# A change to a kernel

A Trainium2 kernel in raw Bass. Each change is traced through the code before it is run; then its result is given, and at the end why.

## The inputs

The reference program's inputs, by name, type and shape:

~~~text
L0_attn_x: float32 [8, 512, 256]
L0_attn_Wq: float32 [256, 1024]
L0_attn_Wk: float32 [256, 256]
L0_attn_Wv: float32 [256, 256]
L0_attn_Wo: float32 [1024, 256]
L0_ffn_Wq: float32 [256, 256]
L0_ffn_bq: float32 [256]
L0_ffn_Wk: float32 [256, 256]
L0_ffn_bk: float32 [256]
L0_ffn_Wv: float32 [256, 256]
L0_ffn_bv: float32 [256]
L0_ffn_Wo: float32 [256, 256]
L0_ffn_bo: float32 [256]
L0_ffn_router_w: float32 [256, 1]
L0_ffn_router_b: float32 [1]
L0_ffn_W1: float32 [4, 256, 1024]
L0_ffn_b1: float32 [4, 1024]
L0_ffn_W2: float32 [4, 1024, 256]
L0_ffn_b2: float32 [4, 256]
L0_ffn_ln1_g: float32 [256]
L0_ffn_ln1_b: float32 [256]
L0_ffn_ln2_g: float32 [256]
L0_ffn_ln2_b: float32 [256]
~~~

## The kernel

This version passes the check below. Parts that the changes do not touch are left out, as marked.

~~~python
from contextlib import ExitStack
import concourse.bass as bass
from concourse import mybir
F32 = mybir.dt.float32
F32R = mybir.dt.float32r
BF16 = mybir.dt.bfloat16
I32 = mybir.dt.int32
ALU = mybir.AluOpType
ACT = mybir.ActivationFunctionType
AX = mybir.AxisListType
P = 128
B = 8
S = 512
D = 256
TT = S // P
KC = D // P
H = 16
EPS = 1e-5
HD = 64
# ... lines 20 to 25 left out
FF = 1024
NE = 4
TOK = 256
TILES = (B * S - NE) // TOK + NE
class Signal:
    def __init__(self, ctx, nc, name, per, credit=0, step=1):
        self.sem = ctx.enter_context(nc.semaphore(name))
        self.per, self.credit, self.step = per, credit, step
    def at(self, b, n):
        return b * (self.per * self.step) + (self.credit + n + 1) * self.step
    def grant(self, eng):
        eng.sem_inc(self.sem, self.credit * self.step)
class LayerNorm:
    def __init__(self, nc, ctx, name, count=TT, turns=1):
        def sb(what, shape):
            return ctx.enter_context(nc.sbuf_tensor(f"{name}_{what}", shape, F32))
        self.nc, self.count = nc, count
        self.stats, self.aggr = sb("stats", [P, count, 6]), sb("aggr", [P, count, 2])
        self.var_eps, self.rstd, self.power = (sb(what, [P, count]) for what in ("var_eps", "rstd", "power"))
        self.stats_done = Signal(ctx, nc, f"{name}_stats_done", count * turns)
        self.aggr_done = Signal(ctx, nc, f"{name}_aggr_done", count * turns)
        self.var_done = Signal(ctx, nc, f"{name}_var_done", turns)
        self.rstd_done = Signal(ctx, nc, f"{name}_rstd_done", turns)
        self.passed = ctx.enter_context(nc.semaphore(f"{name}_passed"))
        self.power_set = ctx.enter_context(nc.semaphore(f"{name}_power_set"))
# ... lines 51 to 57 left out
    def statistics(self, dve, b, src, turn=0):
        for t in range(self.count):
            self.nc.vector.bn_stats(self.stats[:, t, :], src[:, t, :]).then_inc(self.stats_done.sem, 1)
        for t in range(self.count):
            dve.wait_ge(self.stats_done.sem, self.stats_done.at(b, self.count * turn + t))
            dve.sem_inc(self.passed, 1)
# ... lines 64 to 67 left out
    def apply(self, dve, b, src, dst, applied, turn=0):
        dve.wait_ge(self.rstd_done.sem, self.rstd_done.at(b, turn))
        for t in range(self.count):
            self.nc.vector.tensor_scalar(dst[:, t, :], src[:, t, :], self.aggr[:, t, 0:1], self.rstd[:, t:t + 1],
                                         ALU.subtract, ALU.mult).then_inc(applied.sem, 1)
def rotary_attention_phase(nc, x, Wq, Wk, Wv, Wo, rope, slopes, slope_parts, key_rows, ident, place, sorted_z,
# ... lines 74 to 111 left out
    with ExitStack() as ctx:
        def sb(name, shape, dt=F32):
            return ctx.enter_context(nc.sbuf_tensor("a_" + name, shape, dt))
        def ps(name, shape):
            return ctx.enter_context(nc.psum_tensor("a_" + name, shape, F32))
        def sig(name, per, credit=0, step=1):
            return Signal(ctx, nc, "a_" + name, per, credit, step)
# ... lines 119 to 123 left out
        idn = sb("idn", [P, P])
# ... lines 125 to 155 left out
        staged = ctx.enter_context(nc.semaphore("a_staged"))
        loads = ctx.enter_context(nc.semaphore("a_loads"))
        wo_in = ctx.enter_context(nc.semaphore("a_wo_in"))
        slopes_set = ctx.enter_context(nc.semaphore("a_slopes_set"))
        rows_made = ctx.enter_context(nc.semaphore("a_rows_made"))
        alibi_made = ctx.enter_context(nc.semaphore("a_alibi_made"))
        passed = ctx.enter_context(nc.semaphore("a_passed"))
        ones_made = ctx.enter_context(nc.semaphore("a_ones_made"))
# ... lines 164 to 203 left out
        rows = x.rearrange("b (t p) d -> b p t d", p=P)
# ... lines 205 to 209 left out
        block = ctx.enter_context(nc.Block())
        @block.sync
        def _(sp):
            stored.grant(sp)
            sp.dma_start(xn[:, :, :], rows[0]).then_inc(x_in.sem, 16)
            sp.dma_start(idn[:, :], ident).then_inc(staged, 16)
            sp.dma_start(positions, key_rows[1].partition_broadcast(P)).then_inc(staged, 16)
            sp.dma_start(slope_cols, slopes.partition_broadcast(P)).then_inc(staged, 16)
            sp.dma_start(part_cols, slope_parts.partition_broadcast(P)).then_inc(staged, 16)
            sp.dma_start(const_rows, key_rows).then_inc(staged, 16)
            sp.dma_start(wkv[:, :, 0:KV * HD], Wk.rearrange("(c p) n -> p c n", p=P)).then_inc(loads, 16)
            sp.dma_start(wkv[:, :, KV * HD:], Wv.rearrange("(c p) n -> p c n", p=P)).then_inc(loads, 16)
            sp.dma_start(rope_t[:, :, :, :].rearrange("p k t n -> p (k t) n"),
                         rope.rearrange("k (t p) n -> p (k t) n", p=P)).then_inc(loads, 16)
            sp.dma_start(wq[:, :, :], Wq.rearrange("(c p) n -> p c n", p=P)).then_inc(loads, 16)
            heads = Wo.rearrange("(q e a d) n -> e a d q n", e=GRP, a=2, d=HALF)
            for e in range(GRP):
                for a in range(2):
                    sp.dma_start(wo[e * HALF:(e + 1) * HALF, :, a, :], heads[e, a]).then_inc(wo_in, 16)
            def batch(b, more):
                if more:
                    sp.wait_ge(xnT_ps.sem, xnT_ps.at(b, KC - 1))
                    sp.dma_start(xn[:, :, :], rows[b + 1]).then_inc(x_in.sem, 16)
                sp.wait_ge(stored.sem, stored.at(b, -1))
                sp.dma_start(acc[:, :, :], rows[b]).then_inc(res_in.sem, 16)
                sp.wait_ge(acc_done.sem, acc_done.at(b, 1))
                sp.dma_start(out_rows[b], acc[:, :, :]).then_inc(stored.sem, 16)
            passes(sp, batch)
            sp.wait_ge(stored.sem, stored.at(B - 1, 0))
        @block.gpsimd
        def _(pool):
# ... lines 241 to 258 left out
            def gather_fed(b):
                pool.wait_ge(fed_added.sem, fed_added.at(b, -1))
                pool.sem_inc(passed, 1)
                nc.gpsimd.tensor_copy(rows_of[:, :], place[:, bass.ds(b * TT, TT)]).then_inc(rows_known.sem, 1)
                pool.wait_ge(rows_known.sem, rows_known.at(b, 0))
                pool.sem_inc(passed, 1)
# ... lines 265 to 323 left out
        def _(act):
# ... lines 325 to 328 left out
            for g in range(KV):
                nc.scalar.copy(kB[HD:XR, g, :], const_rows).then_inc(rows_made, 1)
            act.wait_ge(rows_made, KV)
            def take_xnT(b):
                for c in range(KC):
                    act.wait_ge(xnT_ps.sem, xnT_ps.at(b, c))
                    nc.scalar.copy(xnT[:, c, :], psR[:, c, :]).then_inc(xnT_sb.sem, 1)
            def high_part(b, n):
                t, i, w = rotated(n)
                if i is None:
                    act.wait_ge(rot_half.sem, rot_half.at(b, n))
                    nc.scalar.copy(v[:, t, :], psS[:, n % 3, KV * HD:]).then_inc(v_done.sem, 1)
                act.wait_ge(rot_sum.sem, rot_sum.at(b, n))
                src = rot[:, n % 2, 0:w].rearrange("p (h d) -> p h d", d=HD)
                if i is None:
                    high = k_tok[:, t, :, 1:3, :]
                    src = src.unsqueeze(2).to_broadcast([P, KV, 2, HD])
                else:
                    high = q_tok[:, t, i * 8:i * 8 + 8, HD:2 * HD]
                nc.scalar.copy(high.bitcast(F32R), src).then_inc(hi_done.sem, 1)
            def take(b, kind, n):
                if kind == "K":
                    act.wait_ge(kT_ps.sem, kT_ps.at(b, 2 * n))
                    nc.scalar.copy(kA[:, n, :], psR[:, bank_of(kind, n), :]).then_inc(kA_done.sem, 1)
                elif kind == "L":
                    act.wait_ge(kT_ps.sem, kT_ps.at(b, 2 * n + 1))
                    nc.scalar.copy(kB[0:HD, n, :], psR[0:HD, bank_of(kind, n), :]).then_inc(kB_done.sem, 1)
                elif kind == "A":
                    act.wait_ge(qAT_ps.sem, qAT_ps.at(b, n))
                    nc.scalar.copy(qA[:, n % RG, :], psR[:, bank_of(kind, n), :]).then_inc(qA_done.sem, 1)
                elif kind == "B":
                    act.wait_ge(qBT_ps.sem, qBT_ps.at(b, n))
                    nc.scalar.copy(qB[:, n % RG, :], psR[0:XR, bank_of(kind, n), :]).then_inc(qB_done.sem, 1)
            def take_output(b, quad):
                act.wait_ge(pv_done.sem, pv_done.at(b, TT * quad + TT - 1))
                nc.scalar.copy(oT[:, quad, :, :], psO[:, :, :]).then_inc(o_taken.sem, 1)
            def take_sums(b, quad):
                act.wait_ge(sums_ps.sem, sums_ps.at(b, quad))
                act.wait_ge(rden_done.sem, rden_done.at(b, quad - 1))
                nc.scalar.copy(den[:, :], psD[:, :]).then_inc(den_taken.sem, 1)
# ... lines 369 to 402 left out
        def _(dve):
# ... lines 404 to 422 left out
            def low_part(b, n):
# ... lines 424 to 426 left out
                if i is None:
                    low, high = k_tok[:, t, :, 0, :], k_tok[:, t, :, 1, :]
                else:
                    hs = slice(i * 8, i * 8 + 8)
                    low, high = q_tok[:, t, hs, 0:HD], q_tok[:, t, hs, HD:2 * HD]
                nc.vector.tensor_tensor(low, src, high, ALU.subtract).then_inc(lo_done.sem, 1)
            def take_max(b, m):
# ... lines 434 to 436 left out
                dve.sem_inc(passed, 1)
# ... lines 438 to 496 left out
        def _(pe):
# ... lines 498 to 511 left out
            def project(b, n):
                t, i, w = rotated(n)
                if n == 0:
                    pe.wait_ge(xnT_sb.sem, xnT_sb.at(b, KC - 1))
# ... lines 516 to 620 left out
            def batch(b, more):
# ... lines 622 to 634 left out
                for part in range(2):
                    weigh(b, QUADS - 1, TT - 1, part)
# ... lines 637 to 640 left out
                    for n in range(2 * QUADS * TT):
                        project_output(b, n)
# ... lines 643 to 649 stand in the diff
    MQ = 2 * MP
    UQ = 8
# ... lines 652 to 654 left out
    with ExitStack() as ctx:
        def sb(name, shape, dt=F32):
            return ctx.enter_context(nc.sbuf_tensor("f_" + name, shape, dt))
        def ps(name, shape):
            return ctx.enter_context(nc.psum_tensor("f_" + name, shape, F32))
        def sig(name, per, credit=0, step=1):
            return Signal(ctx, nc, "f_" + name, per, credit, step)
        wqk = sb("wqk", [P, KC, 2 * D])
        wv = sb("wv", [P, KC, D])
        wo = sb("wo", [P, QUADS, D])
        bqk = sb("bqk", [P, 2 * D])
        bv, bo, g1, b1 = (sb(n, [P, D]) for n in ("bv", "bo", "g1", "b1"))
        idn = sb("idn", [P, P])
# ... lines 668 to 671 left out
        xnT = sb("xnT", [P, KC, S])
# ... lines 673 to 679 left out
        probs = sb("probs", [P, 8, 2, S])
        sums = sb("sums", [P, S])
# ... lines 682 to 687 stand in the diff
        loads = ctx.enter_context(nc.semaphore("f_loads"))
        wo_in = ctx.enter_context(nc.semaphore("f_wo_in"))
        zeroed = ctx.enter_context(nc.semaphore("f_zeroed"))
# ... lines 691 to 696 stand in the diff
        xn_done = sig("xn_done", TT)
        xnb_done = sig("xnb_done", 1, credit=1)
        xnT_ps = sig("xnT_ps", KC, credit=1)
        xnT_sb = sig("xnT_sb", KC)
# ... lines 701 to 725 left out
        rows = x.rearrange("b (t p) d -> b p t d", p=P)
# ... lines 727 to 746 left out
        def passes(engine, batch):
            with engine.Fori(0, B - 1) as b:
                batch(b, True)
            batch(B - 1, False)
        block = ctx.enter_context(nc.Block())
        @block.sync
        def _(sp):
            sp.dma_start(xn[:, :, :], rows[0]).then_inc(x_in.sem, 16)
            sp.dma_start(idn[:, :], ident).then_inc(loads, 16)
            sp.dma_start(wqk[:, :, 0:D], w["Wq"].rearrange("(c p) n -> p c n", p=P)).then_inc(loads, 16)
            sp.dma_start(wqk[:, :, D:], w["Wk"].rearrange("(c p) n -> p c n", p=P)).then_inc(loads, 16)
            sp.dma_start(wv[:, :, :], w["Wv"].rearrange("(c p) n -> p c n", p=P)).then_inc(loads, 16)
            sp.dma_start(bqk[:, 0:D], w["bq"].partition_broadcast(P)).then_inc(loads, 16)
            sp.dma_start(bqk[:, D:], w["bk"].partition_broadcast(P)).then_inc(loads, 16)
            for tile, name in ((bv, "bv"), (bo, "bo"), (g1, "ln1_g"), (b1, "ln1_b")):
                sp.dma_start(tile[:, :], w[name].partition_broadcast(P)).then_inc(loads, 16)
            sp.wait_ge(zeroed, ZEROED)
            heads = w["Wo"].rearrange("(q i d) n -> i d q n", i=4, d=FH)
            for i in range(4):
                sp.dma_start(wo[32 * i:32 * i + FH, :, :], heads[i]).then_inc(wo_in, 16)
            sp.dma_start(sorted_x.rearrange("(n p) d -> p n d", p=P),
# ... lines 768 to 773 stand in the diff
                    sp.sem_inc(passed, 1)
                    sp.wait_ge(xnb_done.sem, xnb_done.at(b, 0))
# ... lines 776 to 781 stand in the diff
            norm_done.grant(pool)
            xnb_done.grant(pool)
# ... lines 784 to 792 left out
            def xnb_sum(b):
                pool.wait_ge(r1_done.sem, r1_done.at(b, -1))
                pool.wait_ge(xn_done.sem, xn_done.at(b, TT - 1))
                bias = bo[:, :].unsqueeze(1).to_broadcast([P, TT, D])
                nc.gpsimd.tensor_tensor(xnb[:, :, :], xn[:, :, :], bias, ALU.add).then_inc(xnb_done.sem, 1)
            def low_parts(b, t):
                pool.wait_ge(hi_done.sem, hi_done.at(b, t))
                src = qk[:, t % 2, :].rearrange("p (a h d) -> p a h d", a=2, d=FH)
                nc.gpsimd.tensor_tensor(q_tok[:, t, :, FH:2 * FH], src[:, 0], q_tok[:, t, :, 0:FH], ALU.subtract)
                nc.gpsimd.tensor_tensor(k_tok[:, t, :, 2 * FH:NEG], src[:, 1], k_tok[:, t, :, 0:FH],
                                        ALU.subtract).then_inc(lo_done.sem, 1)
# ... lines 804 to 807 left out
            def reset_maxima(b):
                pool.wait_ge(qS_ps.sem, qS_ps.at(b, -1))
                pool.sem_inc(passed, 1)
                nc.gpsimd.memset(q_tok[:, :, :, NEG], 0.0).then_inc(neg_reset.sem, 1)
            norm0.raise_variance(pool, 0)
            reset_maxima(0)
            pool.wait_ge(loads, LOADS)
# ... lines 815 to 820 stand in the diff
                if more:
                    norm0.raise_variance(pool, b + 1)
# ... lines 823 to 832 left out
                x1_b = x1[:, bass.ds(b * TT, TT), :]
                gain, offset = (g[:, :].unsqueeze(1).to_broadcast([P, TT, D]) for g in (g1, b1))
                pool.sem_inc(passed, 1)
                nc.gpsimd.tensor_tensor(x1_b, r1[:, :, :], gain, ALU.mult).then_inc(gain_done.sem, 1)
                pool.wait_ge(gain_done.sem, gain_done.at(b, 0))
                pool.sem_inc(passed, 1)
                nc.gpsimd.tensor_tensor(x1_b, x1_b, offset, ALU.add).then_inc(x1_done.sem, 1)
            passes(pool, batch)
        @block.scalar
        def _(act):
# ... lines 843 to 848 left out
            def take_xnT(b):
                for c in range(KC):
                    act.wait_ge(xnT_ps.sem, xnT_ps.at(b, c))
                    nc.scalar.copy(xnT[:, c, :], psR[:, c, :]).then_inc(xnT_sb.sem, 1)
            def high_parts(b, t):
# ... lines 854 to 858 left out
                nc.scalar.copy(k_high.bitcast(F32R),
                               src[:, 1].unsqueeze(2).to_broadcast([P, H, 2, FH])).then_inc(hi_done.sem, 1)
            def take_keys(b, p):
                act.wait_ge(kT_ps.sem, kT_ps.at(b, p))
                nc.scalar.copy(kZ[0:FB, 2 * p % 8, :], psR[0:FB, bank_of("keys", p), :])
                nc.scalar.copy(kZ[FB:, (2 * p + 1) % 8, :], psR[FB:, bank_of("keys", p), :]).then_inc(kZ_done.sem, 1)
            def take_queries(b, p):
                act.wait_ge(qM_ps.sem, qM_ps.at(b, p))
                nc.scalar.copy(qM[:, p % 2, :], psR[:, bank_of("queries", p), :]).then_inc(qM_done.sem, 1)
            def take_shifted(b, p):
                act.wait_ge(qS_ps.sem, qS_ps.at(b, p))
                nc.scalar.copy(qS[:, p % 4, :], psR[:, bank_of("shifted", p), :]).then_inc(qS_done.sem, 1)
            take = {"keys": take_keys, "queries": take_queries, "shifted": take_shifted}
            def take_output(b, quad):
                act.wait_ge(pv_done.sem, pv_done.at(b, 2 * quad + 1))
                nc.scalar.copy(oT[:, quad, :], psO[:, :]).then_inc(o_taken.sem, 1)
# ... lines 875 to 907 left out
        def _(dve):
# ... lines 909 to 928 left out
            def invert_sums(b, quad):
                dve.wait_ge(o_taken.sem, o_taken.at(b, quad))
                dve.wait_ge(norm_done.sem, norm_done.at(b, quad - 1))
                dve.sem_inc(passed, 1)
# ... lines 933 to 975 left out
        def _(pe):
# ... lines 977 to 990 left out
            def project(b, n):
                if n == 0:
                    pe.wait_ge(xnT_sb.sem, xnT_sb.at(b, KC - 1))
# ... lines 994 to 1089 left out
            def batch(b, more):
                for quad in range(QUADS):
                    nxt = quad + 1 < QUADS
                    for u in range(UQ):
# ... lines 1094 to 1102 left out
                        if nxt:
                            scores_for_max(b, (quad + 1) * MQ + 2 * u + 1)
                            for kind, p in extras(quad, u):
                                transposes[kind](b, p)
# ... lines 1107 to 1111 left out
                    for n in range(TT * QUADS):
                        project_output(b, n, False)
            prepare(0)
# ... lines 1115 to 1135 stand in the diff
            return ctx.enter_context(nc.sbuf_tensor("r_" + name, shape, dt))
        ones = sb("ones", [P, P])
        weighed = sb("weighed", [P, 2, D])
# ... lines 1139 to 1145 left out
        expert = sb("expert", [P, CT])
        hot = sb("hot", [P, NE, CT])
        total = sb("total", [P, NE * CT])
        upto = sb("upto", [P, NE * CT])
        ahead = sb("ahead", [P, NE * CT])
        count = sb("count", [P, NE])
        count_i = sb("count_i", [P, NE], I32)
        padded_i = sb("padded_i", [P, NE], I32)
        padded = sb("padded", [P, NE])
        end = sb("end", [P, NE])
        shift = sb("shift", [P, NE])
# ... lines 1157 to 1173 stand in the diff
            nc.gpsimd.memset(shift[:, :], 0.0).then_inc(consts, 1)
            pool.wait_ge(placed, 1)
            for c in range(CT):
                nc.gpsimd.indirect_dma_start(
                    out=sorted_x, out_offset=bass.IndirectOffsetOnAxis(ap=place[:, c:c + 1], axis=0),
                    in_=x1[:, c, :], in_offset=None).then_inc(scattered, 16)
# ... lines 1180 to 1185 stand in the diff
            tokens = hot[:, :, :].rearrange("p e c -> p (e c)")
            nc.tensor.matmul(psP[:, :], tri[:, :], tokens, start=True, stop=True)
            nc.tensor.matmul(psT[:, 0:NE * CT], ones[:, :], tokens, start=True, stop=True).then_inc(sums_ps, 1)
        @block.vector
        def _(dve):
# ... lines 1191 to 1195 left out
            dve.wait_ge(preloaded, 64)
            for c in range(CT):
                if c >= 2:
                    dve.wait_ge(dot_done, c - 1)
                nc.vector.tensor_tensor_reduce(out=weighed[:, c % 2, :], in0=x1[:, c, :], in1=rw[:, :], scale=1.0,
# ... lines 1201 to 1203 left out
            link(nc.vector.tensor_scalar(key[:, :], dots[:, :], rb[:, 0:1], None, ALU.add))
# ... lines 1205 to 1210 left out
            for e in range(NE):
                nc.vector.tensor_scalar(hot[:, e, :], expert[:, :], float(e), None, ALU.is_equal).then_inc(hot_done, 1)
            dve.wait_ge(sums_ps, 1)
            dve.wait_ge(consts, 2)
# ... lines 1215 to 1219 left out
            link(nc.vector.tensor_tensor(count[:, 1:NE], ends[:, 1:NE], ends[:, 0:NE - 1], ALU.subtract))
# ... lines 1221 to 1225 left out
            link(nc.vector.tensor_tensor_scan(end[:, :], ones[:, 0:NE], padded[:, :], 0.0, ALU.mult, ALU.add))
            link(nc.vector.tensor_tensor(shift[:, 1:NE], end[:, 0:NE - 1], ends[:, 0:NE - 1], ALU.subtract))
            flat = row[:, :, :].rearrange("p e c -> p (e c)")
            link(nc.vector.tensor_tensor(flat, psP[:, :], ahead[:, :], ALU.add))
            link(nc.vector.tensor_tensor(row[:, :, :], row[:, :, :],
                                         shift[:, :].unsqueeze(2).to_broadcast([P, NE, CT]), ALU.add))
            link(nc.vector.tensor_tensor(row[:, :, :], row[:, :, :], hot[:, :, :], ALU.mult))
            link(nc.vector.tensor_reduce(row_f[:, :], row[:, :, :].rearrange("p e c -> p c e"), AX.X, ALU.add))
            link(nc.vector.tensor_copy(place[:, :], row_f[:, :]))
            link(nc.vector.tensor_scalar(tile_f[:, 0, :], starts[:, :], end[:, 0:1], None, ALU.is_ge))
            link(nc.vector.scalar_tensor_tensor(tile_f[:, 1, :], starts[:, :], end[:, 1:2], tile_f[:, 0, :],
                                                ALU.is_ge, ALU.add))
# ... lines 1238 to 1261 stand in the diff
        r2 = sb("r2", [P, 2, TC, D])
        z = sb("z", [P, 2, TC, D])
        g2, b2_norm = sb("g2", [P, D]), sb("b2_norm", [P, D])
        norm = LayerNorm(nc, ctx, "e_norm", TC, turns=2)
        psX = ctx.enter_context(nc.psum_tensor("e_psX", [P, 2, 512], F32))
        psH = ctx.enter_context(nc.psum_tensor("e_psH", [P, 4, 512], F32))
        psY = ctx.enter_context(nc.psum_tensor("e_psY", [P, 2, 512], F32))
        passed = ctx.enter_context(nc.semaphore("e_passed"))
        passed_sp = ctx.enter_context(nc.semaphore("e_passed_sp"))
        consts_in = ctx.enter_context(nc.semaphore("e_consts_in"))
# ... lines 1272 to 1286 stand in the diff
        r2_done = sig("r2_done", 2, credit=2)
        normed = sig("normed", 2 * TC)
        gain_done = sig("gain_done", 2, credit=2)
        z_done = sig("z_done", 2)
        stored = [sig(f"stored{k}", 1, credit=1, step=16) for k in range(2)]
        x_tiles = sorted_x.rearrange("(i c p) d -> i p c d", p=P, c=TC)
        z_tiles = sorted_z.rearrange("(i c p) d -> i p c d", p=P, c=TC)
# ... lines 1294 to 1301 stand in the diff
            with engine.Fori(0, LOOPED) as i:
                for k in range(2):
                    step(i, k, 2)
            for t in range(2 * LOOPED, TILES):
                step(t // 2, t % 2, min(2, TILES - 1 - t))
        @block.sync
# ... lines 1308 to 1321 stand in the diff
                    weights.load(sp, 2 * (i + 1) + k, k)
                sp.wait_ge(z_done.sem, z_done.at(i, k))
                sp.dma_start(z_tiles[2 * i + k], z[:, k, :, :]).then_inc(stored[k].sem, 16)
            load_rows(0, 0)
            load_rows(0, 1)
            tiles(sp, step)
            last = divmod(TILES - 1, 2)
            sp.wait_ge(stored[last[1]].sem, stored[last[1]].at(last[0], 0))
            sp.wait_ge(stored[1 - last[1]].sem, stored[1 - last[1]].at((TILES - 2) // 2, 0))
# ... lines 1331 to 1382 stand in the diff
                nc.gpsimd.tensor_tensor(z[:, k, :, :], r2[:, k, :, :], g2[:, :].unsqueeze(1).to_broadcast(wide),
                                        ALU.mult).then_inc(gain_done.sem, 1)
# ... lines 1385 to 1391 stand in the diff
            r2_done.grant(dve)
            h_rest.grant(dve)
            def take_rows(i, k):
                i, place = at_place(i, k)
                dve.wait_ge(xT_ps.sem, xT_ps.at(i, place))
                high, low = (x[:, place, :, :].rearrange("p c n -> p (c n)") for x in (xT_high, xT_low))
# ... lines 1398 to 1409 stand in the diff
                    nc.vector.tensor_tensor(bank(h_low, g), bank(h, g), bank(h_high, g),
# ... lines 1411 to 1417 stand in the diff
                nc.vector.tensor_tensor(r2[:, k, :, :], psY[:, k, :].rearrange("p (c n) -> p c n", c=TC),
                                        xo[:, k, :, :], ALU.add).then_inc(r2_done.sem, 1)
                dve.wait_ge(r2_done.sem, r2_done.at(i, k))
# ... lines 1421 to 1431 stand in the diff
                for c in range(KC):
                    for t in range(TC):
# ... lines 1434 to 1448 stand in the diff
                    parts = [(c, w, x) for c in range(KC)
                             for w, x in ((w1_high, xT_high), (w1_high, xT_low), (w1_low, xT_high))]
                    for n, (c, w, x) in enumerate(parts):
                        last = nc.tensor.matmul(psH[:, m // 2, m % 2 * TOK:(m % 2 + 1) * TOK],
                                                w[:, k, c, m * P:(m + 1) * P], x[:, k, c, :],
                                                start=(n == 0), stop=(n == len(parts) - 1))
                    if m % 2:
# ... lines 1456 to 1462 stand in the diff
                    for n, (m, rows, w) in enumerate(parts):
                        if t == 0 and n < 2 * MC and n % 4 == 0:
                            pe.wait_ge(h_split.sem, h_split.at(i, 4 * k + n // 4))
# ... lines 1466 to 1477 stand in the diff
    inv_freq = 1.0 / np.float32(10000.0) ** (np.arange(0, HD, 2, dtype=np.float32) / np.float32(HD))
    angle = (np.arange(S, dtype=np.float32)[:, None] * inv_freq.astype(np.float32)[None, :]).astype(np.float32)
# ... lines 1480 to 1483 left out
    high = (slopes.view(np.uint32) & np.uint32(0xFFFFF000)).view(np.float32)
    pos = np.arange(S, dtype=np.float32)
    return {
        "rope": np.stack([cos * scale, -sin * scale, sin * scale, cos, -sin, sin]),
        "slopes": slopes,
        "slope_parts": np.stack([high, slopes - high], 1),
# ... lines 1490 to 1492 left out
        "ident": np.eye(P, dtype=np.float32),
# ... lines 1494 to 1498 left out
def block_program(nc, ins, consts, out):
    x = ins["L0_attn_x"]
# ... lines 1501 to 1506 stand in the diff
        with ExitStack() as routed:
            def sb(name, shape):
                return routed.enter_context(nc.sbuf_tensor(name, shape, F32))
            x1 = sb("x1", [P, B * TT, D])
            tri, starts, rw, rb = sb("tri", [P, P]), sb("starts", [P, TILES]), sb("rw", [P, D]), sb("rb", [P, 1])
            preloaded = routed.enter_context(nc.semaphore("preloaded"))
            preloads = [(tri[:, :], consts["before"]),
# ... lines 1514 to 1523 stand in the diff
def kernel(**inputs):
    import numpy as np
# ... lines 1526 to 1529 left out
    def argument(name, a):
        a = np.ascontiguousarray(a)
        arrays[f"in_{name}"] = a
        return nc.dram_tensor(f"in_{name}", a.shape, mybir.dt.from_np(a.dtype), kind="ExternalInput").ap()
    ins = {name: argument(name, inputs[name]) for name in _INS}
    consts = {name: argument(name, a) for name, a in shape_constants().items()}
    out = nc.dram_tensor("out_0", (B, S, D), F32, kind="ExternalOutput").ap()
    block_program(nc, ins, consts, out)
    result = run_bass_kernel_spmd(nc, [arrays], core_ids=[0])
    return np.array(result.results[0]["out_0"])
~~~

## The check

Each version is built for the chip and then run in the instruction-level simulator with its race detector on. The run must end, and the outputs must be finite and agree with the reference within bounds. A version can fail by a data race, a semaphore race, a deadlock, NaN or inf, wrong values, a read of memory that it has not written, or a refusal by the build. The simulator fills memory that was never written with NaN and refuses most reads of bytes that still belong to an earlier tile.

## Change 1, to the kernel above

~~~diff
--- before.py
+++ after.py
@@ -643,7 +643,7 @@
             prepare(0)
             pe.wait_ge(wo_in, WO_LOADS)
             passes(pe, batch)
-def plain_attention_phase(nc, x, w, ident, x1, sorted_x, preloads, preloaded):
+def plain_attention_phase(nc, x, w, ident, x1, sorted_x, preloads, preloaded, w1_parts):
     NB = TT + TT // 2
     QUADS = H // 4
     MP = 2 * TT
@@ -682,6 +682,8 @@
         rsum = sb("rsum", [P, S])
         oT = sb("oT", [P, QUADS, S])
         r1 = sb("r1", [P, TT, D])
+        w1_raw = sb("w1_raw", [P, KC, FF])
+        w1_high, w1_low = sb("w1_high", [P, KC, FF], F32R), sb("w1_low", [P, KC, FF], F32R)
         psS = ps("psS", [P, 4, S])
         psR = ps("psR", [P, RING, S])
         psO = ps("psO", [P, S])
@@ -691,6 +693,10 @@
         cleared = ctx.enter_context(nc.semaphore("f_cleared"))
         passed = ctx.enter_context(nc.semaphore("f_passed"))
         scaled = ctx.enter_context(nc.semaphore("f_scaled"))
+        w1_in = ctx.enter_context(nc.semaphore("f_w1_in"))
+        w1_split = ctx.enter_context(nc.semaphore("f_w1_split"))
+        w1_rest = ctx.enter_context(nc.semaphore("f_w1_rest"))
+        w1_stored = ctx.enter_context(nc.semaphore("f_w1_stored"))
         LOADS = 10 * 16
         ZEROED = 7
         x_in = sig("x_in", 1, step=16)
@@ -768,6 +774,16 @@
                          zeros[:, :].unsqueeze(1).to_broadcast([P, TILES * TOK // P, D])).then_inc(cleared, 16)
             for tile, source in preloads:
                 sp.dma_start(tile, source).then_inc(preloaded, 16)
+            def load_w1(e):
+                sp.dma_start(w1_raw[:, :, :], w["W1"][e].rearrange("(c p) n -> p c n", p=P)).then_inc(w1_in, 16)
+            load_w1(0)
+            for e in range(NE):
+                sp.wait_ge(w1_rest, e + 1)
+                for part, tile in enumerate((w1_high, w1_low)):
+                    sp.dma_start(w1_parts[e, part], tile[:, :, :].rearrange("p c n -> p (c n)").bitcast(F32))\
+                        .then_inc(w1_stored, 16)
+                if e + 1 < NE:
+                    load_w1(e + 1)
             def batch(b, more):
                 if more:
                     sp.wait_ge(xnT_ps.sem, xnT_ps.at(b, KC - 1))
@@ -776,6 +792,7 @@
                     sp.dma_start(xn[:, :, :], rows[b + 1]).then_inc(x_in.sem, 16)
             passes(sp, batch)
             sp.wait_ge(cleared, 16)
+            sp.wait_ge(w1_stored, 2 * NE * 16)
         @block.gpsimd
         def _(pool):
             lo_done.grant(pool)
@@ -815,6 +832,14 @@
             xnb_sum(0)
             for t in range(TT):
                 low_parts(0, t)
+            for e in range(NE):
+                pool.wait_ge(w1_in, 16 * (e + 1))
+                if e > 0:
+                    pool.wait_ge(w1_stored, 2 * 16 * e)
+                nc.gpsimd.tensor_copy(w1_high[:, :, :], w1_raw[:, :, :]).then_inc(w1_split, 1)
+                pool.wait_ge(w1_split, e + 1)
+                nc.gpsimd.tensor_tensor(w1_low[:, :, :], w1_raw[:, :, :], w1_high[:, :, :],
+                                        ALU.subtract).then_inc(w1_rest, 1)
             def batch(b, more):
                 for quad in range(1, QUADS):
                     normalize(b, quad - 1)
@@ -1115,21 +1140,23 @@
             pe.wait_ge(wo_in, 4 * 16)
             passes(pe, batch)
 class ExpertWeights:
-    def __init__(self, nc, ctx, W1, b1, W2, b2, tile_expert):
-        def sb(name, shape):
-            return ctx.enter_context(nc.sbuf_tensor("w_" + name, shape, F32))
-        self.nc, self.sources, self.tile_expert = nc, (W1, b1, W2, b2), tile_expert
-        self.w1, self.w2 = sb("w1", [P, 2, KC, FF]), sb("w2", [P, 2, FF // P, D])
-        self.o1_rows, self.o2 = sb("o1_rows", [FF // P, 2, P]), sb("o2", [P, 2, D])
-        self.w_in = [Signal(ctx, nc, f"w_in{k}", 1, step=64) for k in range(2)]
+    def __init__(self, nc, ctx, w1_parts, tile_expert):
+        def sb(name, shape, dt=F32):
+            return ctx.enter_context(nc.sbuf_tensor("w_" + name, shape, dt))
+        self.nc, self.w1_parts, self.tile_expert = nc, w1_parts, tile_expert
+        self.w1_high, self.w1_low = (sb(n, [P, 2, KC, FF], F32R) for n in ("w1_high", "w1_low"))
+        self.w2_high, self.w2_low = (sb(n, [P, NE, FF // P * D], F32R) for n in ("w2_high", "w2_low"))
+        self.o1, self.o2 = sb("o1", [P, NE * FF // P]), sb("o2", [P, NE, D])
+        self.idn = sb("idn", [P, P])
+        self.w_in = [Signal(ctx, nc, f"w_in{k}", 1, step=32) for k in range(2)]
+    def expert(self, engine, tile):
+        return engine.value_load(self.tile_expert[0:1, bass.ds(tile, 1)], min_val=0, max_val=NE - 1)
     def load(self, sp, tile, k):
-        W1, b1, W2, b2 = self.sources
-        e = sp.value_load(self.tile_expert[0:1, bass.ds(tile, 1)], min_val=0, max_val=NE - 1)
-        sp.dma_start(self.w1[:, k, :, :], W1[e].rearrange("(c p) n -> p c n", p=P)).then_inc(self.w_in[k].sem, 16)
-        sp.dma_start(self.w2[:, k, :, :], W2[e].rearrange("(m p) n -> p m n", p=P)).then_inc(self.w_in[k].sem, 16)
-        sp.dma_start(self.o1_rows[:, k, :], b1[e].rearrange("(m p) -> m p", p=P)).then_inc(self.w_in[k].sem, 16)
-        sp.dma_start(self.o2[:, k, :], b2[e].partition_broadcast(P)).then_inc(self.w_in[k].sem, 16)
-def routing_phase(nc, x1, tri, starts, rw, rb, preloaded, place, tile_expert, sorted_x, weights):
+        e = self.expert(sp, tile)
+        for part, high_or_low in enumerate((self.w1_high, self.w1_low)):
+            sp.dma_start(high_or_low[:, k, :, :].rearrange("p c n -> p (c n)").bitcast(F32),
+                         self.w1_parts[e, part]).then_inc(self.w_in[k].sem, 16)
+def routing_phase(nc, x1, tri, starts, rw, rb, preloaded, place, tile_expert, sorted_x, weights, W2, b1, b2, ident):
     CT = B * TT
     with ExitStack() as ctx:
         def sb(name, shape, dt=F32):
@@ -1157,17 +1184,43 @@
         row = sb("row", [P, NE, CT])
         row_f = sb("row_f", [P, CT])
         tile_f = sb("tile_f", [P, 2, TILES])
+        o1_rows = sb("o1_rows", [NE * FF // P, P])
+        w2 = sb("w2", [P, 2, FF // P * D])
         psP = ctx.enter_context(nc.psum_tensor("r_psP", [P, NE * CT], F32))
         psT = ctx.enter_context(nc.psum_tensor("r_psT", [P, 512], F32))
+        psB = ctx.enter_context(nc.psum_tensor("r_psB", [P, 512], F32))
         consts, dot_done, hot_done, sums_ps, chain, placed, scattered = (
             ctx.enter_context(nc.semaphore("r_" + n)) for n in
             ("consts", "dot_done", "hot_done", "sums_ps", "chain", "placed", "scattered"))
+        o1_in, o2_in, w2_in, o1_ps, o1_sb, w2_split, w2_rest = (
+            ctx.enter_context(nc.semaphore("r_" + n)) for n in
+            ("o1_in", "o2_in", "w2_in", "o1_ps", "o1_sb", "w2_split", "w2_rest"))
         block = ctx.enter_context(nc.Block())
         @block.sync
         def _(sp):
+            def load_w2(e):
+                sp.dma_start(w2[:, e % 2, :].rearrange("p (m n) -> p m n", n=D),
+                             W2[e].rearrange("(m p) n -> p m n", p=P)).then_inc(w2_in, 16)
+            sp.dma_start(weights.idn[:, :], ident).then_inc(o1_in, 16)
+            sp.dma_start(o1_rows[:, :], b1.rearrange("e (m p) -> (e m) p", p=P)).then_inc(o1_in, 16)
+            for e in range(2):
+                load_w2(e)
+            sp.dma_start(weights.o2[:, :, :], b2.partition_broadcast(P)).then_inc(o2_in, 16)
             sp.wait_ge(placed, 1)
             for k in range(2):
                 weights.load(sp, k, k)
+            for e in range(2, NE):
+                sp.wait_ge(w2_rest, e - 1)
+                load_w2(e)
+            sp.wait_ge(o2_in, 16)
+        @block.scalar
+        def _(act):
+            for e in range(NE):
+                act.wait_ge(w2_in, 16 * (e + 1))
+                nc.scalar.copy(weights.w2_high[:, e, :], w2[:, e % 2, :]).then_inc(w2_split, 1)
+                if e == 0:
+                    act.wait_ge(o1_ps, 1)
+                    nc.scalar.copy(weights.o1[:, :], psB[:, 0:NE * FF // P]).then_inc(o1_sb, 1)
         @block.gpsimd
         def _(pool):
             nc.gpsimd.memset(ones[:, :], 1.0).then_inc(consts, 1)
@@ -1180,6 +1233,9 @@
             pool.wait_ge(scattered, 16 * CT)
         @block.tensor
         def _(pe):
+            pe.wait_ge(o1_in, 32)
+            rows = NE * FF // P
+            nc.tensor.transpose(psB[:, 0:rows], o1_rows[:, :], weights.idn[0:rows, 0:rows]).then_inc(o1_ps, 1)
             pe.wait_ge(preloaded, 64)
             pe.wait_ge(consts, 2)
             pe.wait_ge(hot_done, NE)
@@ -1238,24 +1294,24 @@
             link(nc.vector.scalar_tensor_tensor(tile_f[:, 0, :], starts[:, :], end[:, 2:3], tile_f[:, 1, :],
                                                 ALU.is_ge, ALU.add))
             nc.vector.tensor_copy(tile_expert[:, :], tile_f[:, 0, :]).then_inc(placed, 1)
-def experts_phase(nc, weights, gain, offset, ident, sorted_x, sorted_z):
+            for e in range(NE):
+                dve.wait_ge(w2_split, e + 1)
+                nc.vector.tensor_tensor(weights.w2_low[:, e, :], w2[:, e % 2, :], weights.w2_high[:, e, :],
+                                        ALU.subtract).then_inc(w2_rest, 1)
+def experts_phase(nc, weights, gain, offset, sorted_x, sorted_z):
     MC = FF // P
     TC = TOK // P
     NG = MC // 2
-    NW = KC * FF // 512
     LOOPED = (TILES - 3) // 2
     with ExitStack() as ctx:
         def sb(name, shape, dt=F32):
             return ctx.enter_context(nc.sbuf_tensor("e_" + name, shape, dt))
         def sig(name, per, credit=0, step=1):
             return Signal(ctx, nc, "e_" + name, per, credit, step)
-        w1, w2, o1_rows, o2, w_in = weights.w1, weights.w2, weights.o1_rows, weights.o2, weights.w_in
-        idn = sb("idn", [P, P])
-        o1 = sb("o1", [P, 2, MC])
+        o1, o2, w_in, idn = weights.o1, weights.o2, weights.w_in, weights.idn
+        w1_high, w1_low, w2_high, w2_low = weights.w1_high, weights.w1_low, weights.w2_high, weights.w2_low
         xs = sb("xs", [P, 2, TC, D])
         h = sb("h", [P, MC, TOK])
-        w1_high, w1_low = (sb(n, [P, 2, KC, FF], F32R) for n in ("w1_high", "w1_low"))
-        w2_high, w2_low = (sb(n, [P, 2, MC, D], F32R) for n in ("w2_high", "w2_low"))
         xT_high, xT_low = (sb(n, [P, 2, KC, TOK], F32R) for n in ("xT_high", "xT_low"))
         h_high, h_low = (sb(n, [P, MC, TOK], F32R) for n in ("h_high", "h_low"))
         xo = sb("xo", [P, 2, TC, D])
@@ -1272,15 +1328,10 @@
         x_in = [sig(f"x_in{k}", 1, step=16) for k in range(2)]
         xT_ps = sig("xT_ps", 2)
         xT_sb = sig("xT_sb", 2)
-        o1_ps = sig("o1_ps", 2)
-        o1_sb = sig("o1_sb", 2)
         h_ps = sig("h_ps", MC)
         h_sb = sig("h_sb", MC, credit=4)
         h_split = sig("h_split", MC)
         h_rest = sig("h_rest", MC, credit=4)
-        w_split = sig("w_split", 4 * NW)
-        w1_rest = sig("w1_rest", 2 * NW)
-        w2_rest = sig("w2_rest", 2 * NW)
         xT_split = sig("xT_split", 2)
         y_ps = sig("y_ps", 2)
         xo_done = sig("xo_done", 2)
@@ -1294,8 +1345,6 @@
         block = ctx.enter_context(nc.Block())
         def at_place(i, k):
             return (i, k) if k < 2 else (i + 1, 0)
-        def chunk(weights, place, q):
-            return weights[:, place, :, :].rearrange("p a n -> p (a n)")[:, q * 512:(q + 1) * 512]
         def bank(tile, g):
             return tile[:, 2 * g:2 * g + 2, :].rearrange("p a n -> p (a n)")
         def tiles(engine, step):
@@ -1308,14 +1357,13 @@
         def _(sp):
             for s in stored:
                 s.grant(sp)
-            sp.dma_start(idn[:, :], ident).then_inc(consts_in, 16)
             sp.dma_start(g2[:, :], gain.partition_broadcast(P)).then_inc(consts_in, 16)
             sp.dma_start(b2_norm[:, :], offset.partition_broadcast(P)).then_inc(consts_in, 16)
             def load_rows(i, k):
                 sp.dma_start(xs[:, k, :, :], x_tiles[2 * i + k]).then_inc(x_in[k].sem, 16)
             def step(i, k, follow):
                 if follow == 2:
-                    for done, n in ((h_ps, NG * k), (w2_rest, NW * k + NW - 1), (xo_done, k)):
+                    for done, n in ((h_ps, NG * k + NG - 1), (xo_done, k)):
                         sp.wait_ge(done.sem, done.at(i, n))
                         sp.sem_inc(passed_sp, 1)
                     load_rows(i + 1, k)
@@ -1331,52 +1379,34 @@
         @block.scalar
         def _(act):
             h_sb.grant(act)
-            def split_weights(i, k):
-                i, place = at_place(i, k)
-                act.wait_ge(w_in[place].sem, w_in[place].at(i, 0))
-                for high, whole in ((w1_high, w1), (w2_high, w2)):
-                    for q in range(NW):
-                        nc.scalar.copy(chunk(high, place, q), chunk(whole, place, q)).then_inc(w_split.sem, 1)
             def step(i, k, follow):
-                act.wait_ge(o1_ps.sem, o1_ps.at(i, k))
-                nc.scalar.copy(o1[:, k, :], psY[:, k, 0:MC]).then_inc(o1_sb.sem, 1)
-                act.wait_ge(o1_sb.sem, o1_sb.at(i, k))
+                e = weights.expert(act, 2 * i + k)
                 for g in range(NG):
                     n = NG * k + g
                     act.wait_ge(h_ps.sem, h_ps.at(i, n))
                     act.wait_ge(h_rest.sem, h_rest.at(i, n - NG))
                     for m in (2 * g, 2 * g + 1):
                         last = nc.scalar.activation(h[:, m, :], psH[:, g, m % 2 * TOK:(m % 2 + 1) * TOK],
-                                                    ACT.Relu, bias=o1[:, k, m:m + 1])
+                                                    ACT.Relu, bias=o1[:, bass.ds(e * MC + m, 1)])
                     last.then_inc(h_sb.sem, 1)
                     act.wait_ge(h_sb.sem, h_sb.at(i, n))
                     nc.scalar.copy(bank(h_high, g), bank(h, g)).then_inc(h_split.sem, 1)
-                if follow:
-                    split_weights(i, k + 1)
-            split_weights(0, 0)
             tiles(act, step)
         @block.gpsimd
         def _(pool):
             gain_done.grant(pool)
             norm.set_power(pool)
-            pool.wait_ge(consts_in, 48)
+            pool.wait_ge(consts_in, 32)
             wide = [P, TC, D]
             def residual(i, k):
+                e = weights.expert(pool, 2 * i + k)
                 pool.wait_ge(x_in[k].sem, x_in[k].at(i, 0))
-                pool.wait_ge(w_in[k].sem, w_in[k].at(i, 0))
                 pool.wait_ge(r2_done.sem, r2_done.at(i, k - 2))
-                nc.gpsimd.tensor_tensor(xo[:, k, :, :], xs[:, k, :, :], o2[:, k, :].unsqueeze(1).to_broadcast(wide),
+                nc.gpsimd.tensor_tensor(xo[:, k, :, :], xs[:, k, :, :],
+                                        o2[:, bass.ds(e, 1), :].to_broadcast(wide),
                                         ALU.add).then_inc(xo_done.sem, 1)
-            def split_rest(i, k):
-                i, place = at_place(i, k)
-                for q in range(NW):
-                    pool.wait_ge(w_split.sem, w_split.at(i, 2 * NW * place + NW + q))
-                    nc.gpsimd.tensor_tensor(chunk(w2_low, place, q), chunk(w2, place, q), chunk(w2_high, place, q),
-                                            ALU.subtract).then_inc(w2_rest.sem, 1)
             def step(i, k, follow):
                 residual(i, k)
-                if follow:
-                    split_rest(i, k + 1)
                 norm.raise_variance(pool, i, k)
                 pool.wait_ge(normed.sem, normed.at(i, TC * k + TC - 1))
                 pool.wait_ge(stored[k].sem, stored[k].at(i, -1))
@@ -1385,7 +1415,6 @@
                 pool.wait_ge(gain_done.sem, gain_done.at(i, k))
                 nc.gpsimd.tensor_tensor(z[:, k, :, :], z[:, k, :, :], b2_norm[:, :].unsqueeze(1).to_broadcast(wide),
                                         ALU.add).then_inc(z_done.sem, 1)
-            split_rest(0, 0)
             tiles(pool, step)
         @block.vector
         def _(dve):
@@ -1398,12 +1427,6 @@
                 nc.vector.tensor_copy(high, psX[:, place, :]).then_inc(xT_split.sem, 1)
                 dve.wait_ge(xT_split.sem, xT_split.at(i, place))
                 nc.vector.tensor_tensor(low, psX[:, place, :], high, ALU.subtract).then_inc(xT_sb.sem, 1)
-            def split_rest(i, k):
-                i, place = at_place(i, k)
-                for q in range(NW):
-                    dve.wait_ge(w_split.sem, w_split.at(i, 2 * NW * place + q))
-                    nc.vector.tensor_tensor(chunk(w1_low, place, q), chunk(w1, place, q), chunk(w1_high, place, q),
-                                            ALU.subtract).then_inc(w1_rest.sem, 1)
             def step(i, k, follow):
                 for g in range(NG):
                     dve.wait_ge(h_split.sem, h_split.at(i, NG * k + g))
@@ -1411,7 +1434,6 @@
                                             ALU.subtract).then_inc(h_rest.sem, 1)
                 if follow:
                     take_rows(i, k + 1)
-                    split_rest(i, k + 1)
                 dve.wait_ge(y_ps.sem, y_ps.at(i, k))
                 dve.wait_ge(xo_done.sem, xo_done.at(i, k))
                 dve.wait_ge(gain_done.sem, gain_done.at(i, k - 2))
@@ -1421,11 +1443,9 @@
                 norm.statistics(dve, i, r2[:, k, :, :], k)
                 norm.apply(dve, i, r2[:, k, :, :], r2[:, k, :, :], normed, k)
             take_rows(0, 0)
-            split_rest(0, 0)
             tiles(dve, step)
         @block.tensor
         def _(pe):
-            pe.wait_ge(consts_in, 48)
             def transpose_tile(i, k):
                 i, place = at_place(i, k)
                 pe.wait_ge(x_in[place].sem, x_in[place].at(i, 0))
@@ -1434,15 +1454,10 @@
                         last = nc.tensor.transpose(psX[:, place, c * TOK + t * P:c * TOK + (t + 1) * P],
                                                    xs[:, place, t, c * P:(c + 1) * P], idn[:, :])
                 last.then_inc(xT_ps.sem, 1)
-            def transpose_offsets(i, k):
-                i, place = at_place(i, k)
-                pe.wait_ge(w_in[place].sem, w_in[place].at(i, 0))
-                pe.wait_ge(r2_done.sem, r2_done.at(i, place - 2))
-                pe.sem_inc(passed, 1)
-                nc.tensor.transpose(psY[:, place, 0:MC], o1_rows[:, place, :], idn[0:MC, 0:MC]).then_inc(o1_ps.sem, 1)
             def step(i, k, follow):
+                e = weights.expert(pe, 2 * i + k)
                 pe.wait_ge(xT_sb.sem, xT_sb.at(i, k))
-                pe.wait_ge(w1_rest.sem, w1_rest.at(i, NW * k + NW - 1))
+                pe.wait_ge(w_in[k].sem, w_in[k].at(i, 0))
                 for m in range(MC):
                     if m % 2 == 0:
                         pe.wait_ge(h_sb.sem, h_sb.at(i, 4 * k + m // 2 - 4))
@@ -1456,7 +1471,7 @@
                         last.then_inc(h_ps.sem, 1)
                 if follow:
                     transpose_tile(i, k + 1)
-                pe.wait_ge(w2_rest.sem, w2_rest.at(i, NW * k + NW - 1))
+                pe.wait_ge(r2_done.sem, r2_done.at(i, k - 2))
                 parts = [(m, h_high, w) for m in range(MC) for w in (w2_high, w2_low)]
                 parts += [(m, h_low, w2_high) for m in range(MC)]
                 for t in range(TC):
@@ -1466,12 +1481,10 @@
                         if t == 0 and n == 2 * MC:
                             pe.wait_ge(h_rest.sem, h_rest.at(i, 4 * k + 3))
                         last = nc.tensor.matmul(psY[:, k, t * D:(t + 1) * D], rows[:, m, t * P:(t + 1) * P],
-                                                w[:, k, m, :], start=(n == 0), stop=(n == len(parts) - 1))
+                                                w[:, bass.ds(e, 1), m * D:(m + 1) * D]
+                                                .rearrange("p e n -> p (e n)"), start=(n == 0), stop=(n == len(parts) - 1))
                 last.then_inc(y_ps.sem, 1)
-                if follow:
-                    transpose_offsets(i, k + 1)
             transpose_tile(0, 0)
-            transpose_offsets(0, 0)
             tiles(pe, step)
 def shape_constants():
     import numpy as np
@@ -1501,6 +1514,7 @@
     w = {n[len("L0_ffn_"):]: ap for n, ap in ins.items() if n.startswith("L0_ffn_")}
     sorted_x = nc.dram_tensor("sorted_x", (TILES * TOK, D), F32, kind="Internal").ap()
     sorted_z = nc.dram_tensor("sorted_z", (TILES * TOK, D), F32, kind="Internal").ap()
+    w1_parts = nc.dram_tensor("w1_parts", (NE, 2, P, KC * FF), F32, kind="Internal").ap()
     with ExitStack() as ctx:
         place = ctx.enter_context(nc.sbuf_tensor("place", [P, B * TT], I32))
         tile_expert = ctx.enter_context(nc.sbuf_tensor("tile_expert", [P, TILES], I32))
@@ -1514,10 +1528,11 @@
                         (starts[:, :], consts["tile_starts"].partition_broadcast(P)),
                         (rw[:, :], w["router_w"].rearrange("d a -> (d a)").partition_broadcast(P)),
                         (rb[:, :], w["router_b"].partition_broadcast(P))]
-            plain_attention_phase(nc, x, w, consts["ident"], x1, sorted_x, preloads, preloaded)
-            weights = ExpertWeights(nc, routed, w["W1"], w["b1"], w["W2"], w["b2"], tile_expert)
-            routing_phase(nc, x1, tri, starts, rw, rb, preloaded, place, tile_expert, sorted_x, weights)
-            experts_phase(nc, weights, w["ln2_g"], w["ln2_b"], consts["ident"], sorted_x, sorted_z)
+            plain_attention_phase(nc, x, w, consts["ident"], x1, sorted_x, preloads, preloaded, w1_parts)
+            weights = ExpertWeights(nc, routed, w1_parts, tile_expert)
+            routing_phase(nc, x1, tri, starts, rw, rb, preloaded, place, tile_expert, sorted_x, weights,
+                          w["W2"], w["b1"], w["b2"], consts["ident"])
+            experts_phase(nc, weights, w["ln2_g"], w["ln2_b"], sorted_x, sorted_z)
         rotary_attention_phase(nc, x, *(ins["L0_attn_" + n] for n in ("Wq", "Wk", "Wv", "Wo")), consts["rope"],
                                consts["slopes"], consts["slope_parts"], consts["key_rows"], consts["ident"],
                                place, sorted_z, out)
~~~

### Trace

1. Hunks in order.
 - Attention signature gains `w1_parts`.
 - `w1_raw`, `w1_high`, `w1_low` are added, 2×1024×4 = 8 KiB per partition each, with four semaphores.
 - sync gets `load_w1` and a store loop over four experts, plus a final wait on `w1_stored`.
 - gpsimd gets a copy and a subtract per expert.
 - `ExpertWeights` keeps two slots of split W1 and all four experts of split W2, `o1`, `o2`, `idn`; `w_in` steps by 32.
 - Routing gets `o1_rows`, `w2` (two slots), `psB`, seven semaphores, sync loads, a scalar block, one transpose and a vector loop.
 - Experts lose the weight splits, `o1_ps`, `o1_sb`, `w_split`, `w1_rest`, `w2_rest`; e is now a register on four engines.
 - `block_program` adds a DRAM tensor and passes arguments.

2. Space. Weights now hold w1 parts 2×16 KiB and w2 parts 2×32 KiB, 96 KiB, plus `o2` 4 KiB and small tiles. Before, the raw pair held 32 KiB and the experts' four split tiles 64 KiB, also 96 KiB, with `o2` 2 KiB and `o1_rows` 1 KiB. The experts' peak hardly moves. The attention phase grows by 24 KiB, and its total cannot be formed because tile lines are left out.

3. W1 split, e = 0. sync issues `load_w1(0)`. gpsimd waits `w1_in` 16, copies to `w1_high`, waits `w1_split` 1, subtracts, and increments `w1_rest` to 1. Only one W1 load is ever in flight: `load_w1(e + 1)` follows `sp.wait_ge(w1_rest, e + 1)`. So 16, 32, 48, 64 can each be met by only one load's completion. The Pool pair has the semaphore wait that the Trainium skill asks for between Q7 cores.

4. Can `w1_high` be overwritten while a store reads it? At e = 1 gpsimd waits `w1_stored` 32; the two stores of e = 0 make exactly 32, and those of e = 1 need `w1_rest` 2, which comes later. At e = 3 the wait is 96, again the full sum. Closed by `pool.wait_ge(w1_stored, 2 * 16 * e)`. The raw tile is reused only after the subtract, which itself waited for the copy.

5. Does this stall the first batch? sync holds at `w1_rest`, which needs gpsimd past `low_parts(0, t)`. `xn` of batch 0 was issued before, and the printed later sync work loads only batch b+1. No cycle shows. `sp.wait_ge(w1_stored, 2 * NE * 16)`, 128, covers all eight stores before routing reads `w1_parts`.

6. F32R operands. The stores and loads use `.bitcast(F32)` on the SBUF side and `w1_parts` is F32, so no DMA cast arises on sync. The bytes are values that gpsimd wrote as F32R. Whether the builder wants a producer typed F32R is not shown by the lines.

7. Routing, transpose. `o1_in` is raised by the `idn` and `o1_rows` loads, and the tensor engine waits 32, the full sum. The transpose takes [32, 128] to `psB[:, 0:32]` with a 32×32 identity. scalar reads it after `o1_ps` 1. `psB` is 2 KiB, a bank of its own, so no conflict with `psP` or `psT` arises from it.

8. Routing, W2 loads. The lines are `for e in range(2): load_w2(e)`, each ending `.then_inc(w2_in, 16)`, and on scalar `act.wait_ge(w2_in, 16 * (e + 1))`. Is anything between the loads of e = 0 and e = 1? Nothing: both are issued back to back by sync, into slots 0 and 1, with the same semaphore.

9. Value by value: each load ends in up to 16 separate +1 updates, one per DMA engine. scalar's first wait is `w2_in` >= 16. With both loads in flight, 10 updates from load 0 and 6 from load 1 also give 16. The Trainium skill's DMA page says just this: with two DMAs in flight on one semaphore, a wait for the first can pass before it has fully landed, and sharing an issuing engine gives no FIFO completion. So `nc.scalar.copy(weights.w2_high[:, 0, :], w2[:, 0, :])` can read unlanded bytes of slot 0.

10. Does some other line order it? scalar's first instruction in the block is that wait. Neither `o1_ps` nor `placed` precedes it on scalar; `sp.wait_ge(placed, 1)` stands after both loads and gates only later loads. Nothing closes the suspicion. Other shared DMA semaphores, among them `o1_in` 32, `w1_stored` and `preloaded` 64, are waited to the full sum in flight; the expert phase's `x_in`, `stored` and `w_in` have one semaphore per slot.

11. Later trips. e = 2 is loaded after `w2_rest` 1, when load 1 may still be in flight; scalar's wait for 32 can then be met partly by load 2's updates. e = 3 follows `w2_rest` 2, which needs the split of e = 1, while load 2 may be pending, so the wait for 48 has the same flaw. The slot reuse itself is sound: the vector subtract waits `w2_split`, so `w2_rest` follows both reads of the slot.

12. End of routing. vector's W2 loop runs after `placed`, so sync's `w2_rest` waits have a source; no deadlock. `weights.load` puts two DMAs on `w_in[k]`, 32 in all, and the tensor engine waits 32(i+1), the full sum.

13. Experts, W1 slot reuse. sync waits `h_ps.at(i, NG * k + NG - 1)`, the last first-layer group of that tile, before loading tile 2(i+1)+k into slot k. All readers of `w1_high` and `w1_low` are those matmuls. `xs` is protected by the same wait and by `xo_done`. Only one pair of loads per slot is in flight.

14. Experts, `psY`. The wait moved: `r2_done.at(i, k - 2)` with per 2 and credit 2 is 2i+k+1. For i = 0, k = 0 it is 1, met by the grant of 2; for i = 1, k = 0 it is 3, the first tile's residual, which read `psY[:, 0]`. Sound. With `transpose_offsets` gone no other writer of `psY` is left.

15. Dynamic operands. `o1[:, bass.ds(e * MC + m, 1)]` has e up to 3 and m up to 7, column 31 of 32. `w[:, bass.ds(e, 1), m * D:(m + 1) * D]` reaches 2048 of 2048. `o2[:, bass.ds(e, 1), :]` broadcasts [P, 1, D] to [P, 2, D]. `o1`, `o2` and `idn` are written in routing under waits (`o2_in` 16, `o1_in` 32).

16. Weighing. The one fault in the printed lines is `w2_in`: its wait for 16 can be met by a mixture of two loads' increments, and this holds from the first routing trip. The semaphore ambiguity comes first; the read of `w2` slot 0 without order is its consequence and could be named as a data race or unwritten read instead. A builder objection to the bitcast loads is possible but not shown. The forecast is a semaphore race on `w2_in` in routing.

Verdict before the run: it fails with a semaphore race (chance of passing: 12 in 100).

### Result

The version failed with a semaphore race.

~~~text
SemaphoreRace: Activation (I-2813) waits for semaphore $164 r_w2_in >= 16, which can be met by SP (I-2763) (incremented it to 16) and also by SP (I-2764) (incremented it to 32): on hardware the wait may pass after either.
~~~

## Trying a fix

Steps 8 to 11 found it: Activation (I-2813) makes the wait for `r_w2_in` 16, while SP I-2763 and I-2764 are loads 0 and 1. Each slot needs its own semaphore and count; reuse through `w2_rest` then leaves one load in flight per semaphore, without serializing the slots.

~~~diff
--- before.py
+++ after.py
@@ -1193,7 +1193,8 @@
             ctx.enter_context(nc.semaphore("r_" + n)) for n in
             ("consts", "dot_done", "hot_done", "sums_ps", "chain", "placed", "scattered"))
-        o1_in, o2_in, w2_in, o1_ps, o1_sb, w2_split, w2_rest = (
+        o1_in, o2_in, o1_ps, o1_sb, w2_split, w2_rest = (
             ctx.enter_context(nc.semaphore("r_" + n)) for n in
-            ("o1_in", "o2_in", "w2_in", "o1_ps", "o1_sb", "w2_split", "w2_rest"))
+            ("o1_in", "o2_in", "o1_ps", "o1_sb", "w2_split", "w2_rest"))
+        w2_in = [ctx.enter_context(nc.semaphore(f"r_w2_in{k}")) for k in range(2)]
         block = ctx.enter_context(nc.Block())
         @block.sync
@@ -1201,5 +1202,5 @@
             def load_w2(e):
                 sp.dma_start(w2[:, e % 2, :].rearrange("p (m n) -> p m n", n=D),
-                             W2[e].rearrange("(m p) n -> p m n", p=P)).then_inc(w2_in, 16)
+                             W2[e].rearrange("(m p) n -> p m n", p=P)).then_inc(w2_in[e % 2], 16)
             sp.dma_start(weights.idn[:, :], ident).then_inc(o1_in, 16)
             sp.dma_start(o1_rows[:, :], b1.rearrange("e (m p) -> (e m) p", p=P)).then_inc(o1_in, 16)
@@ -1217,5 +1218,5 @@
         def _(act):
             for e in range(NE):
-                act.wait_ge(w2_in, 16 * (e + 1))
+                act.wait_ge(w2_in[e % 2], 16 * (e // 2 + 1))
                 nc.scalar.copy(weights.w2_high[:, e, :], w2[:, e % 2, :]).then_inc(w2_split, 1)
                 if e == 0:
~~~

Experts 0 and 2 raise one semaphore to 16 and 32, experts 1 and 3 the other. Load 2 waits for `w2_rest` 1 and load 3 for 2, each after scalar has consumed the slot's earlier count, so neither can fill an earlier wait. The patch adds one semaphore and no tile. The main risk is a second fault in the expert phase, which the message's stop in routing may have hidden; its printed slot counts appear sound. Chance of passing: 85 in 100.

The patched version passed the check.

The run confirms that one semaphore per slot removes the race and that no fault showed behind it in routing or the expert phase; the patched version was not run on a chip. The patch cures the fault: load 2 follows scalar's wait for load 0, and load 3 the wait for load 1. Loads 0 and 1 still overlap, nothing of the change is given up, and the printed lines show no other place to mend.

## Why change 1 failed

The deciding rule is on the Trainium skill's DMA page: each in-flight buffer whose load is waited for alone needs its own semaphore, because completion increments arrive per engine and not in issue order. Before the change, the W2 loads were counted on `w_in[k]`, one semaphore per slot, and were waited for only with the slot's full sum of 64.

A run of the failing version on a chip could go wrong: the copy to `w2_high` can read unlanded bytes of `w2`, and that page reports stale reads observed on trn2 in this pattern.

The trace in hindsight. The forecast of the trace was right. Steps 8 to 10 decided it, and step 11's later trips recount correctly.

Step 3 misstates one rule: both Pool instructions start at the same partition and cover all 128, so each Q7 core reads only what it wrote itself, and the rule between different cores does not ask for that wait.

Step 7's "a bank of its own" for `psB` rests on the allocator's placement, which is not printed. The patched version keeps `psB` and shows no conflict in the simulator.

Step 6's doubt about the `bitcast(F32)` transfers is settled for the build and the check, because the patched version keeps those lines. Step 2 left the attention phase's space total open behind omitted lines; the patched version keeps those tiles and builds. Step 5's lack of a deadlock is likewise borne out.

To carry over. When DMAs share one semaphore, check at each wait below their full sum whether a DMA that the wait does not count can be in flight together with one that it counts; if it can, its early engine increments can meet the wait meant for the earlier one.
